# A change to a kernel

A Trainium2 kernel in raw Bass. Each change is traced through the code before it is run; then its result is given, and at the end why.

## The inputs

The reference program's inputs, by name, type and shape:

~~~text
x: float32 [512, 512]
src: int32 [8704]
dst: int32 [8704]
edge_type_4: int32 [8704]
edge_weight: float32 [8704]
L0_gnn_Wqkv: float32 [1536, 512]
L0_gnn_bqkv: float32 [1536]
L0_gnn_Wo: float32 [512, 512]
L0_gnn_bo: float32 [512]
L0_gnn_W1: float32 [512, 512]
L0_gnn_b1: float32 [512]
L0_gnn_g1: float32 [512]
L0_gnn_beta1: float32 [512]
L0_gnn_g2: float32 [512]
L0_gnn_beta2: float32 [512]
L1_gnn_W: float32 [512, 512]
L1_gnn_b: float32 [512]
L2_gnn_self_W: float32 [512, 512]
L2_gnn_self_b: float32 [512]
L2_gnn_rel_W: float32 [4, 512, 512]
L2_gnn_rel_b: float32 [4, 512]
L2_gnn_ln1_w: float32 [512]
L2_gnn_ln1_b: float32 [512]
L2_gnn_W1: float32 [512, 1024]
L2_gnn_b1: float32 [1024]
L2_gnn_W2: float32 [1024, 512]
L2_gnn_b2: float32 [512]
L2_gnn_ln2_w: float32 [512]
L2_gnn_ln2_b: float32 [512]
L3_gnn_Wq: float32 [512, 512]
L3_gnn_Wk: float32 [512, 512]
L3_gnn_Wv: float32 [512, 512]
L3_gnn_Wo: float32 [512, 512]
L3_gnn_ln1_g: float32 [512]
L3_gnn_ln1_b: float32 [512]
L3_gnn_ln2_g: float32 [512]
L3_gnn_ln2_b: float32 [512]
L3_gnn_W1: float32 [512, 256]
L3_gnn_b1: float32 [256]
L3_gnn_W2: float32 [256, 512]
L3_gnn_b2: float32 [512]
~~~

## The kernel

This version passes the check below. Parts that the changes do not touch are left out, as marked.

~~~python
from contextlib import ExitStack
import numpy as np
import concourse.bass as bass
from concourse import mybir
F32, F32R = mybir.dt.float32, mybir.dt.float32r
F16, BF16 = mybir.dt.float16, mybir.dt.bfloat16
I32, U32, U16 = mybir.dt.int32, mybir.dt.uint32, mybir.dt.uint16
ALU = mybir.AluOpType
ACT = mybir.ActivationFunctionType
AX_X = mybir.AxisListType.X
P = 128
N = 512
D = 512
# ... lines 14 to 29 stand in the diff
MASK = 1e9
# ... lines 31 to 37 stand in the diff
           + [("w3_q", K, D), ("w3_k", K, D), ("w3_v", K, D), ("w3_o", K, D), ("w3_1", K, D // 2), ("w3_2", K // 2, D)])
W = {name: n for n, (name, _, _) in enumerate(WEIGHTS)}
QUARTERS = [(n, k) for n, (_, ks, _) in enumerate(WEIGHTS) for k in range(ks)]
def psum_plan():
# ... lines 42 to 47 left out
            use(("score", a, m), m % 3)
            use(("probT", a, m), 3 + m % 3)
        for p in range(HEADS // 2):
            use(("mix", a, p), 6 + p % 2)
# ... lines 52 to 58 stand in the diff
    for s in range(3):
        for b in range(8):
            use(("counts", s, b), b)
    attention(0)
    tiles("o0", 0)
    tiles("turn0", 4)
    tiles("countsT", 0)
# ... lines 66 to 84 left out
    tiles("o3", 0)
    tiles("turn4", 4)
    tiles("hid3", 0, 2)
    tiles("f3", 4)
    return plan
PLAN = psum_plan()
# ... lines 91 to 98 stand in the diff
        def sb(name, shape, dt):
            return ctx.enter_context(nc.sbuf_tensor(name, shape, dt))
        def region(*phases):
            made = {}
            for phase in phases[:-1]:
                with ExitStack() as c:
                    for name, shape, dt in phase:
                        made[name] = c.enter_context(nc.sbuf_tensor(name, shape, dt))
            for name, shape, dt in phases[-1]:
                made[name] = sb(name, shape, dt)
            return made
        def sem(name):
# ... lines 111 to 131 stand in the diff
        std = sb("std", [P, 40], F32)
        rstd = sb("rstd", [P, 40], F32)
        peak = sb("peak", [P, 2 * ITEMS], F32)
        total = sb("total", [P, 2 * ITEMS], F32)
# ... lines 136 to 183 stand in the diff
            eng.wait_ge(full[b], n + 1)
        def wait_freed(eng, name):
            b, n = PLAN[name]
            eng.wait_ge(free[b], n + 1)
        def frees(ins, name):
            ins.then_inc(free[PLAN[name][0]], 1)
            return ins
        def ps(name):
            return bank[PLAN[name][0]]
        def chainer(eng, semaphore):
            count = [0]
            def link(ins):
                count[0] += 1
                ins.then_inc(semaphore, 1)
                eng.wait_ge(semaphore, count[0])
            return link
        block = ctx.enter_context(nc.Block())
        def piece(n, k):
            name, _, width = WEIGHTS[n]
            return weights[name][k * P:(k + 1) * P, :]
# ... lines 204 to 222 stand in the diff
                    eng.wait_ge(s["w_low"], q - 2)
                width = WEIGHTS[n][2]
# ... lines 225 to 237 stand in the diff
                eng.dma_start(out.rearrange("(i p) d -> p i d", p=P)[:, i, :], x[:, i, :]).then_inc(s["stored"], 16)
            eng.wait_ge(s["stored"], 16 * T)
        @block.gpsimd
        def _(pool):
            link = chainer(pool, s["pool_chain"])
            def cast(n):
                name, ks, width = WEIGHTS[n]
                if n >= WSLOTS:
                    before = WEIGHTS[n - WSLOTS][0]
                    if before in W_LAST:
                        wait_full(pool, W_LAST[before])
                    else:
                        pool.wait_ge(s["rel_used"], int(before[-1]) + 1)
# ... lines 251 to 308 stand in the diff
            def residual(L, src, slot, loads, use):
                pool.wait_ge(ld_par[slot], 16 * loads)
                for i in range(T):
                    use(i)
                    pool.tensor_tensor(y[:, i, :], src[:, i, :], par[:, slot, :], ALU.add).then_inc(s["res_ready"], 1)
            residual(1, h, 4, 1, lambda i: pool.wait_ge(s["normed"], i + 1))
            cast(6)
            for i in range(T):
                pool.wait_ge(s["cph_ready"], i + 1)
                pool.tensor_tensor(cpl[:, i, :], call[:, i, :], cph[:, i, :], ALU.subtract).then_inc(s["cpl_ready"], 1)
# ... lines 319 to 340 left out
        def _(pe):
# ... lines 342 to 345 left out
            def finish(mm, name):
                mm.then_inc(full[PLAN[name][0]], 1)
            def product(name, left, right, ks=K, start=True, stop=True):
                for k in range(ks):
# ... lines 350 to 352 left out
                    mm = pe.matmul(ps(name)[:], ah, bh, start=False, stop=stop and k == ks - 1)
                return mm
            def w_ready(n):
                pe.wait_ge(s["w_low"], QUARTERS.index((n, WEIGHTS[n][1] - 1)) + 1)
            def w_tile(n, c=None):
                def get(k):
                    cut = slice(0, WEIGHTS[n][2]) if c is None else slice(c * P, (c + 1) * P)
                    return wh[n % WSLOTS][:, k, cut], wl[n % WSLOTS][:, k, cut]
                return get
            def t_tile(i=None):
                cut = slice(0, N) if i is None else slice(i * P, (i + 1) * P)
                return lambda k: (th[:, k, cut], tl[:, k, cut])
            def chunk(c, total_c, sweep, slot, names, first, last, counted):
# ... lines 366 to 372 stand in the diff
                if not last:
                    mm.then_inc(s[f"hot_used{sweep}"], 1)
            def sweep(w, blocks, before, names):
                for name in names:
                    begin(name)
                for slot in range(RING):
                    chunk(slot, before + slot + 1, w, slot, names, slot == 0, False, True)
                with pe.Fori(1, blocks - 1) as b:
                    for slot in range(RING):
                        chunk(None, b * RING + (before + slot + 1), w, slot, names, False, False, True)
                for slot in range(RING):
                    c = (blocks - 1) * RING + slot
                    chunk(c, before + c + 1, w, slot, names, False, slot == RING - 1, True)
# ... lines 386 to 391 left out
            def rows(name, w, ready, ks=K):
# ... lines 393 to 397 left out
            def turn(t, src, ln):
                for i in range(T):
                    pe.wait_ge(s["normed"], 4 * ln + i + 1)
                    begin((f"turn{t}", i))
                    for f in range(K):
                        mm = pe.transpose(ps((f"turn{t}", i))[:, f * P:(f + 1) * P], src[:, i, f * P:(f + 1) * P], ident[:])
                    finish(mm, (f"turn{t}", i))
            def attention(a, base):
# ... lines 406 to 408 left out
                for m in range(ITEMS + 5):
# ... lines 410 to 415 left out
                    if 2 <= m < ITEMS + 2:
# ... lines 417 to 419 left out
                        for j in range(T):
                            mm = pe.transpose(ps(("probT", a, t))[:, j * P:(j + 1) * P], sp[:, t % 4, j * P:(j + 1) * P], ident[:])
                        finish(mm, ("probT", a, t))
                    t = m - 4
                    if t >= 0 and t % (2 * T) == 2 * T - 1:
# ... lines 425 to 428 left out
                        begin(name)
                        for j in range(T):
                            for e in range(2):
                                hd = 2 * p + e
# ... lines 433 to 446 stand in the diff
            rows("o0", 3, tt(4))
            turn(0, h, 0)
            for i in range(T):
                begin(("countsT", i))
                pe.wait_ge(s["call_ready"], T)
                for j in range(T):
                    mm = pe.transpose(ps(("countsT", i))[:, j * P:(j + 1) * P], call[:, j, i * P:(i + 1) * P], ident[:])
# ... lines 454 to 457 left out
            for f in range(K):
                begin(("z1", f))
                cut = slice(f * P, (f + 1) * P)
# ... lines 461 to 464 left out
            def gathered(r):
                pe.wait_ge(s["countl_ready"], T * (r + 1))
                for f in range(K):
                    begin(("z2", r, f))
                    cut = slice(f * P, (f + 1) * P)
# ... lines 470 to 472 left out
                for k in range(T):
                    pe.matmul(ps(("z2", r, 4))[:], ones[:], countl[:, k, :], start=k == 0, stop=False)
                    mm = pe.matmul(ps(("z2", r, 4))[:], ones[:], counth[:, k, :], start=False, stop=k == T - 1)
                finish(mm, ("z2", r, 4))
            def spread(r):
                w_ready(7 + r)
                pe.wait_ge(s["zh_ready"], K * (r + 1))
                pe.wait_ge(s["zl_ready"], K * (r + 1))
                for i in range(T):
# ... lines 482 to 484 left out
                    cut = slice(i * P, (i + 1) * P)
                    mm = product(name, lambda k: (zh[:, r % 2, k, cut], zl[:, r % 2, k, cut]), w_tile(7 + r), K, start=r == 0, stop=False)
                mm.then_inc(s["rel_used"], 1)
# ... lines 488 to 497 left out
            pe.wait_ge(s["ld_rel"], 64)
# ... lines 499 to 510 left out
            for i in range(T):
                name, cut = ("f2", i), slice(i * P, (i + 1) * P)
# ... lines 513 to 525 left out
            for i in range(T):
                name, cut = ("f3", i), slice(i * P, (i + 1) * P)
# ... lines 528 to 530 left out
        def _(act):
            link = chainer(act, s["act_chain"])
            def load_par(slot, name):
                act.dma_start(par[:, slot, :], rows_of[name].to_broadcast([P, D])).then_inc(ld_par[slot], 16)
            def high(name, dst, semaphore):
                wait_full(act, name)
                act.copy(dst, ps(name)[:]).then_inc(semaphore, 1)
            def turned(t):
                for i in range(T):
                    wait_full(act, (f"turn{t}", i))
                    act.copy(th[:, :, i * P:(i + 1) * P], ps((f"turn{t}", i))[:].rearrange("p (f n) -> p f n", f=K)).then_inc(s["th_ready"], 1)
# ... lines 542 to 546 left out
            def attention(a, base):
                for m in range(ITEMS + 3):
                    if m < ITEMS:
                        act.wait_ge(s["peaked"], base + m + 1)
                        c = base + m
                        act.activation(sp[:, m % 4, :], sp[:, m % 4, :], ACT.Exp, bias=peak[:, c:c + 1], scale=-1.0,
                                       accum_out=total[:, c:c + 1]).then_inc(s["exped"], 1)
                    t = m - 3
                    if t >= 0:
# ... lines 556 to 559 left out
                        frees(act.copy(probT[:, hd % 4, :, i * P:(i + 1) * P],
                                       ps(("probT", a, t))[:].rearrange("p (j n) -> p j n", j=T)), ("probT", a, t))
                        wait_freed(act, ("probT", a, t))
                        act.sem_inc(s["probT_ready"], 1)
                    if m >= 12 and (m - 12) % (2 * T) == 0:
                        mixed(a, (m - 12) // (2 * T))
# ... lines 566 to 590 stand in the diff
                    if c:
                        act.wait_ge(s["unpacked"], 8 * c)
                    frees(act.copy(packed[:, i, :], ps(("counts", c, i))[:]), ("counts", c, i))
                for i in range(T):
                    for pair in range(2):
                        n = 8 * c + 2 * i + pair
                        slot = 2 * (i % 2) + pair
                        wait_freed(act, ("counts", c, 4 * pair + i))
# ... lines 599 to 602 left out
                        act.activation(hi[:, slot, :], hi[:, slot, :], ACT.Identity, bias=const[:, 2:3]).then_inc(s["hi_ready"], 1)
# ... lines 604 to 608 left out
            for i in range(T):
                act.wait_ge(s["log_in"], i + 1)
                act.activation(logc[:, i, :], logc[:, i, :], ACT.Ln).then_inc(s["log_ready"], 1)
# ... lines 612 to 615 left out
            for i in range(T):
                act.copy(cph[:, i, :], call[:, i, :]).then_inc(s["cph_ready"], 1)
            act.wait_ge(s["res_ready"], 8)
# ... lines 619 to 634 left out
            for i in range(T):
                act.wait_ge(s["normed"], 4 * 3 + i + 1)
                act.copy(rowh2[:, i, :], x[:, i, :]).then_inc(s["rowh_ready"], 1)
            def count_high(r):
                if r:
                    wait_full(act, ("z2", r - 1, 4))
                for i in range(T):
                    act.copy(counth[:, i, :], counts[:, r // 2, r % 2, i, :]).then_inc(s["counth_ready"], 1)
            def z_high(r):
# ... lines 644 to 648 left out
                if r == 0:
                    act.wait_ge(s["deg_zero"], 2)
                frees(act.copy(deg_rows[32 * r:32 * r + 1, :], ps(("z2", r, 4))[32 * r:32 * r + 1, :]), ("z2", r, 4))
                wait_freed(act, ("z2", r, 4))
                act.sem_inc(s["degr_ready"], 1)
# ... lines 654 to 673 left out
            act.wait_ge(s["res_ready"], 16)
# ... lines 675 to 682 left out
            for f in range(K):
                wait_freed(act, ("k3", f))
                act.sem_inc(s["k_ready"], 1)
# ... lines 686 to 688 left out
            for f in range(2):
# ... lines 690 to 692 left out
                act.copy(hidh[:, f, :], hidden[:, f, :]).then_inc(s["hidh_ready"], 1)
# ... lines 694 to 696 left out
        def _(dve):
            link = chainer(dve, s["dve_chain"])
            def low(name, dst, highs, count, done):
# ... lines 700 to 702 left out
                dve.sem_inc(done, 1)
            def turned(t, n):
                for i in range(T):
                    cut = slice(i * P, (i + 1) * P)
# ... lines 707 to 716 left out
            def apply(L, i, t, gain=None, shift=None, to=None):
# ... lines 718 to 720 left out
                if gain is None:
                    dve.tensor_scalar(to, t, mv[:, c, 0:1], rstd[:, c:c + 1], ALU.subtract, ALU.mult).then_inc(s["normed"], 1)
# ... lines 723 to 726 left out
            def apply_and_add(L, gain, shift):
                for i in range(T):
                    apply(L, i, y[:, i, :], gain, shift)
                    dve.wait_ge(s["normed"], 4 * L + i + 1)
                    link(dve.tensor_tensor(y[:, i, :], y[:, i, :], x[:, i, :], ALU.add))
# ... lines 732 to 803 stand in the diff
                frees(dve.tensor_tensor(v[:, i, :], ps(("v0", i))[:], par[:, 0, :], ALU.add), ("v0", i))
                wait_freed(dve, ("v0", i))
                dve.sem_inc(s["v_ready"], 1)
            def unpack(c, i, n_ready, tile):
                for pair in range(2):
# ... lines 809 to 812 left out
                    if c:
                        dve.tensor_tensor(pk, pk, lo, ALU.add).then_inc(s["digits_added"], 1)
                        dve.wait_ge(s["digits_added"], n_ready + (pair - 8))
                        dve.scalar_tensor_tensor(out=lo, in0=hi[:, slot, :], scalar=-BASE, in1=pk, op0=ALU.mult, op1=ALU.add)
                        dve.tensor_tensor(up, up, hi[:, slot, :], ALU.add).then_inc(s["unpacked"], 1)
                    else:
                        dve.scalar_tensor_tensor(out=lo, in0=hi[:, slot, :], scalar=-BASE, in1=pk, op0=ALU.mult, op1=ALU.add)
                        dve.tensor_copy(up, hi[:, slot, :]).then_inc(s["unpacked"], 1)
            before = 0
            for c in range(3):
                w = 1 + c
                if c == 0:
# ... lines 825 to 842 stand in the diff
                        dve.wait_ge(s["unpacked"], 8 * c)
                    frees(dve.tensor_copy(packed[:, 4 + i, :], ps(("counts", c, 4 + i))[:]), ("counts", c, 4 + i))
            for i in range(T):
                unpack(2, i, 16 + 2 * i + 1, i)
            def attention(a, base, mask):
                for m in range(ITEMS + 1):
                    if m < ITEMS:
# ... lines 850 to 853 left out
                        if m == 0:
                            dve.wait_ge(s["bias_loaded" if a == 0 else "bias3_ready"], 16 if a == 0 else T)
# ... lines 856 to 858 left out
                        dve.sem_inc(s["peaked"], 1)
                    if m >= 1:
# ... lines 861 to 864 left out
                        if mask is None:
                            ins = dve.tensor_scalar(sp[:, t % 4, :], sp[:, t % 4, :], scale[:, c:c + 1], None, ALU.mult)
                        else:
                            ins = dve.tensor_scalar(sp[:, t % 4, :], sp[:, t % 4, :], scale[:, c:c + 1], mask(t % T), ALU.mult, ALU.mult)
                        ins.then_inc(s["scaled"], 1)
# ... lines 870 to 880 left out
            for i in range(T):
# ... lines 882 to 884 left out
                dve.sem_inc(s["call_ready"], 1)
            for i in range(T):
                dve.wait_ge(s["res_ready"], i + 1)
# ... lines 888 to 895 left out
            for i in range(T):
# ... lines 897 to 899 left out
                dve.sem_inc(s["log_in"], 1)
# ... lines 901 to 904 left out
                dve.sem_inc(s["deg_ready"], 1)
# ... lines 906 to 914 left out
            for i in range(T):
                cut = slice(i * P, (i + 1) * P)
# ... lines 917 to 978 left out
            def hid_low(f, count):
                dve.wait_ge(s["hidh_ready"], count)
                dve.tensor_tensor(hidl[:, f, :], hidden[:, f % 4, :], hidh[:, f, :], ALU.subtract).then_inc(s["hidl_ready"], 1)
            for f in range(8):
                hid_low(f, f + 1)
            for i in range(T):
                dve.wait_ge(s["res_ready"], 12 + i + 1)
# ... lines 986 to 991 left out
            for f in range(K):
# ... lines 993 to 995 left out
                dve.sem_inc(s["q_ready"], 1)
            for i in range(T):
# ... lines 998 to 1000 left out
                dve.sem_inc(s["v_ready"], 1)
# ... lines 1002 to 1012 left out
            for i in range(T):
                dve.wait_ge(s["res_ready"], 16 + i + 1)
# ... lines 1015 to 1019 left out
def kernel(**inputs):
# ... lines 1021 to 1024 left out
    def give(name, a):
        a = np.ascontiguousarray(a)
        arrays[name] = a
        return nc.dram_tensor(name, a.shape, mybir.dt.from_np(a.dtype), kind="ExternalInput").ap()
# ... lines 1029 to 1034 stand in the diff
        weights[f"w0_{part}"] = qkv[:, n * D:(n + 1) * D]
    weights["w0_o"] = give("w0_o", get["L0_gnn_Wo"].T)
    weights["w0_1"] = give("w0_1", get["L0_gnn_W1"].T)
    weights["w1"] = give("w1", get["L1_gnn_W"])
    weights["w2_self"] = give("w2_self", get["L2_gnn_self_W"])
    rel = give("w2_rel", get["L2_gnn_rel_W"])
# ... lines 1041 to 1050 left out
    rows_of = {name: give(name, row(a)) for name, a in {
        "b0_v": get["L0_gnn_bqkv"][2 * D:], "b0_o": get["L0_gnn_bo"], "b0_1": get["L0_gnn_b1"],
        "g0_1": get["L0_gnn_g1"], "c0_1": get["L0_gnn_beta1"], "g0_2": get["L0_gnn_g2"], "c0_2": get["L0_gnn_beta2"],
        "b1": get["L1_gnn_b"], "b2_self": get["L2_gnn_self_b"], "b2_2": get["L2_gnn_b2"],
        "g2_1": get["L2_gnn_ln1_w"], "c2_1": get["L2_gnn_ln1_b"], "g2_2": get["L2_gnn_ln2_w"], "c2_2": get["L2_gnn_ln2_b"],
        "b3_2": get["L3_gnn_b2"], "g3_1": get["L3_gnn_ln1_g"], "c3_1": get["L3_gnn_ln1_b"],
# ... lines 1057 to 1070 stand in the diff
~~~

## The check

Each version is built for the chip and then run in the instruction-level simulator with its race detector on. The run must end, and the outputs must be finite and agree with the reference within bounds. A version can fail by a data race, a semaphore race, a deadlock, NaN or inf, wrong values, a read of memory that it has not written, or a refusal by the build. The simulator fills memory that was never written with NaN and refuses most reads of bytes that still belong to an earlier tile.

## Change 1, to the kernel above

~~~diff
--- before.py
+++ after.py
@@ -14,16 +14,17 @@
 T = N // P
 K = D // P
 E = 8704
-ROW = 70
-ROWS = -(-E // ROW)
-LAST = E - (ROWS - 1) * ROW
+CHUNKS = E // P
+WINDOW = 3
+GROUP = 4
 CELLS = N * N
 HEADS = 8
 HD = D // HEADS
 ITEMS = HEADS * T
-RING = 5
-TBLOCKS = ROW // RING
-CBLOCKS = (4, 5, 5)
+RING = 4
+TBLOCKS = CHUNKS // RING
+CBLOCKS = (5, 6, 6)
+STATIC = 52
 BASE = 4096.0
 MID = 1600.0
 ROUND = 12582912.0
@@ -31,7 +32,8 @@
 OUT_OF_RANGE = float(2 ** 20)
 EPS = 1e-5
 WSLOTS = 3
-assert max(CBLOCKS) * RING * ROWS < 4096 and sum(CBLOCKS) == TBLOCKS
+assert E == CHUNKS * P and max(CBLOCKS) * RING * P < 4096 and sum(CBLOCKS) == TBLOCKS
+assert RING == GROUP and STATIC + (CBLOCKS[0] - 1) * RING == CHUNKS
 WEIGHTS = ([("w0_q", K, D), ("w0_k", K, D), ("w0_v", K, D), ("w0_o", K, D), ("w0_1", K, D), ("w1", K, D), ("w2_self", K, D)]
            + [(f"w2_rel{r}", K, D) for r in range(4)]
            + [("w2_1a", K, D), ("w2_1b", K, D), ("w2_2a", K, D), ("w2_2b", K, D)]
@@ -52,7 +54,6 @@
     def tiles(name, first, n=4):
         for i in range(n):
             use((name, i), first + i % 4)
-    tiles("rows", 0)
     tiles("q0", 4)
     tiles("k0", 0)
     tiles("v0", 4)
@@ -91,8 +92,8 @@
 W_LAST = {"w0_q": ("q0", 3), "w0_k": ("k0", 3), "w0_v": ("v0", 3), "w0_o": ("o0", 3), "w0_1": ("f0", 3), "w1": ("g1", 3),
           "w2_self": ("self2", 3), "w2_1a": ("hid2", 3), "w2_1b": ("hid2", 7), "w2_2a": ("f2", 3), "w2_2b": ("f2", 3),
           "w3_q": ("q3", 3), "w3_k": ("k3", 3), "w3_v": ("v3", 3), "w3_o": ("o3", 3), "w3_1": ("hid3", 1), "w3_2": ("f3", 3)}
-def build(nc, x0, x0t, edges, edge_w, weights, rows_of, cols_of, rel_b, ident_d, iota_d, later_d, power_d, out):
-    sums_dram = nc.dram_tensor("row_sums", (CELLS, 1), F32, kind="Internal").ap()
+def build(nc, x0, x0t, edges, edge_rows, edge_w, weights, rows_of, cols_of, rel_b, ident_d, iota_d, later_d, out):
+    keys_dram = nc.dram_tensor("edge_keys", (1, E), F32, kind="Internal").ap()
     bias_dram = nc.dram_tensor("edge_bias", (CELLS, 1), F32, kind="Internal").ap()
     by_tile = lambda d: d.rearrange("(i p n) o -> p i (n o)", i=T, p=P)
     with ExitStack() as ctx:
@@ -111,21 +112,17 @@
             return ctx.enter_context(nc.semaphore(name))
         bank = [ctx.enter_context(nc.psum_tensor(f"bank{b}", [P, 512], F32)) for b in range(8)]
         ident = sb("ident", [P, P], F32)
-        iota = sb("iota", [P, N], F16)
+        iota = sb("iota", [P, 2 * N], F16)
         const = sb("const", [P, 4], F32)
-        power = sb("power", [P, 2], F32)
-        ei = sb("ei", [P, 3, ROW], I32)
-        ef = sb("ef", [P, 3, ROW], F32)
-        ew = sb("ew", [P, ROW], F32)
-        key = sb("key", [P, ROW], F32)
-        keyt = sb("keyt", [P, ROW], F32)
-        own = sb("own", [P, ROW], F32)
-        own_power = sb("own_power", [P, ROW], F32)
-        digit = sb("digit", [P, 2, ROW], F32)
-        pack = sb("pack", [P, 2, ROW], F32)
-        cell_at = sb("cell_at", [P, ROW], U32)
-        got = sb("got", [P, ROW], F32)
-        spare = sb("spare", [P, 2, ROW], F32)
+        ef = sb("ef", [P, 3, CHUNKS], F32)
+        ew = sb("ew", [P, CHUNKS], F32)
+        ewn = sb("ewn", [P, CHUNKS], F32)
+        key = sb("key", [P, CHUNKS], F32)
+        dup = sb("dup", [P, CHUNKS], F32)
+        high_pair = sb("high_pair", [P, CHUNKS], F32)
+        pair_dst = sb("pair_dst", [P, CHUNKS], F32)
+        digit = sb("digit", [P, CHUNKS], F32)
+        cell_at = sb("cell_at", [P, CHUNKS], U32)
         cols = sb("cols", [P, 18], F32)
         stats = sb("stats", [P, 8, 6], F32)
         mv = sb("mv", [P, 40, 2], F32)
@@ -136,48 +133,50 @@
         scale = sb("scale", [P, 2 * ITEMS], F32)
         deg = sb("deg", [P, 6, T], F32)
         ones = sb("ones", [P, P], F32R)
-        rel_rows = sb("rel_rows", [P, D], F32)
-        deg_rows = sb("deg_rows", [P, N], F32)
         wh = [sb(f"wh{s}", [P, K, D], F32R) for s in range(WSLOTS)]
         wl = [sb(f"wl{s}", [P, K, D], F32R) for s in range(WSLOTS)]
         wraw = sb("wraw", [P, 3, D], F32)
-        counts = sb("counts", [P, 2, 2, T, N], U16)
         nbias = sb("nbias", [P, T, N], F32)
-        x = sb("x", [P, T, D], F32)
-        h = sb("h", [P, T, D], F32)
+        xh = region([("keyb", [P, E + (WINDOW - 1) * P], F32)],
+                    [("counts", [P, 2, 2, T, N], U16), ("x", [P, T, D], F32), ("h", [P, T, D], F32),
+                     ("rel_rows", [P, D], F32), ("deg_rows", [P, N], F32)])
+        keyb, counts, x, h, rel_rows, deg_rows = (xh[k] for k in ("keyb", "counts", "x", "h", "rel_rows", "deg_rows"))
         y = sb("y", [P, T, D], F32)
         th = sb("th", [P, K, N], F32R)
         tl = sb("tl", [P, K, N], F32R)
         par = sb("par", [P, 6, D], F32)
-        ab = region([("same", [P, ROW, ROW], F16), ("later", [P, ROW, ROW], F16)],
+        ab = region([("ei", [P, 3, CHUNKS], I32), ("er", [CHUNKS, 2, P], I32), ("row_key", [CHUNKS, P], F32)],
                     [("rowh1", [P, T, D], F32R), ("rowl1", [P, T, D], F32R)],
                     [("rowh2", [P, T, D], F32R), ("rowl2", [P, T, D], F32R), ("counth", [P, T, N], F32R), ("countl", [P, T, N], F32R)],
                     [("gap", [P, 24 * 256], F32), ("hidden", [P, 4, N], F32)],
-                    [("gap0", [P, 24 * 256], F32), ("sums", [P, T, N], F32)],
                     [("gap1", [P, 24 * 256], F32), ("hi", [P, 4, N], F32)],
                     [("gap2", [P, 24 * 256], F32), ("logc", [P, T, N], F32)],
                     [("qT", [P, K, N], F32), ("kT", [P, K, N], F32), ("v", [P, T, D], F32), ("sp", [P, 4, N], F32)])
-        cc = region([("hot", [P, RING, 3, N], BF16), ("packed", [P, 8, N], F32)],
+        cc = region([("hot", [P, RING, 3, N], BF16), ("packed", [P, 8, N], F32), ("later", [P, WINDOW * P], F16), ("eq", [P, GROUP, WINDOW * P], F16)],
                     [("call", [P, T, N], F32), ("cph", [P, T, N], F32R), ("cpl", [P, T, N], F32R)],
                     [("hidh", [P, 8, N], F32R), ("hidl", [P, 8, N], F32R)],
                     [("zh", [P, 2, K, N], F32R), ("zl", [P, 2, K, N], F32R)],
                     [("probT", [P, 4, T, N], F32)])
-        same, later, sums, hi, logc, hidden = (ab[k] for k in ("same", "later", "sums", "hi", "logc", "hidden"))
+        hi, logc, hidden = (ab[k] for k in ("hi", "logc", "hidden"))
         qT, kT, v, sp = (ab[k] for k in ("qT", "kT", "v", "sp"))
         rowh1, rowl1, rowh2, rowl2, counth, countl = (ab[k] for k in ("rowh1", "rowl1", "rowh2", "rowl2", "counth", "countl"))
         hot, packed, call, cph, cpl = (cc[k] for k in ("hot", "packed", "call", "cph", "cpl"))
+        later, eq = cc["later"], cc["eq"]
+        ei, er, row_key = ab["ei"], ab["er"], ab["row_key"]
         zh, zl, hidh, hidl, probT = (cc[k] for k in ("zh", "zl", "hidh", "hidl", "probT"))
         full = [sem(f"full{b}") for b in range(8)]
         free = [sem(f"free{b}") for b in range(8)]
         s = {n: sem(n) for n in (
-            "ld_edge", "ld_const", "ld_xt", "ld_x", "ld_w0", "ld_w1", "ld_w2", "cast0", "cast1", "w_low", "ld_rel", "ld_cols",
-            "dve_chain", "act_chain", "pool_chain", "edge_pad", "w_pad", "keys", "edges_float", "own_done",
-            "hot_ready", "hot_used0", "hot_used1", "hot_used2", "hot_used3",
-            "x_high", "x_low", "res_ready", "sums_out", "sums_stored", "gathered", "picked", "bias_init", "bias_cleared", "scattered", "bias_loaded",
+            "ld_edge", "ld_rows", "ld_ew", "ld_iota", "ld_later", "ld_ident", "ld_xt", "ld_x", "ld_w0", "ld_w1", "ld_w2", "cast0", "cast1", "w_low", "ld_rel", "ld_cols",
+            "dve_chain", "act_chain", "pool_chain", "row_keys", "keys_stored", "tail_keys", "dups", "placed", "dups_done", "w_high",
+            "hot_ready", "hot_used1", "hot_used2", "hot_used3",
+            "x_high", "x_low", "res_ready", "bias_init", "bias_cleared", "bias_loaded",
             "hi_ready", "unpacked", "digits_added", "q_ready", "k_ready", "v_ready", "peaked", "exped", "scaled", "probT_ready",
             "th_ready", "tl_ready", "var", "dev", "normed", "const_ready", "call_ready", "log_in", "log_ready", "deg_ready", "root", "dinv",
             "bias3_ready", "cph_ready", "cpl_ready", "rowh_ready", "rowl_ready", "counth_ready", "countl_ready",
             "zh_ready", "zl_ready", "rel_used", "hid_ready", "hidh_ready", "hidl_ready", "degr_ready", "deg_zero", "call_loops", "stored")}
+        ld_keys = [sem(f"ld_keys{k}") for k in range(4)]
+        scattered = [sem(f"scattered{k}") for k in range(WINDOW)]
         ld_par = [sem(f"ld_par{k}") for k in range(6)]
         def wait_full(eng, name):
             b, n = PLAN[name]
@@ -204,19 +203,9 @@
         @block.sync
         def _(sp_):
             eng = sp_
-            eng.wait_ge(s["edge_pad"], 1)
-            for a in range(3):
-                eng.dma_start(ei[0:ROWS - 1, a, :], edges[a, 0:(ROWS - 1) * ROW].rearrange("(p j) -> p j", j=ROW)).then_inc(s["ld_edge"], 16)
-                eng.dma_start(ei[ROWS - 1:ROWS, a, 0:LAST], edges[a, (ROWS - 1) * ROW:E].rearrange("(p j) -> p j", p=1)).then_inc(s["ld_edge"], 16)
-            eng.dma_start(iota[:], iota_d.to_broadcast([P, N])).then_inc(s["ld_const"], 16)
-            eng.dma_start(power[:], power_d).then_inc(s["ld_const"], 16)
-            eng.dma_start(later[:].rearrange("p a b -> p (a b)"), later_d.to_broadcast([P, ROW * ROW])).then_inc(s["ld_const"], 16)
-            eng.dma_start(ident[:], ident_d).then_inc(s["ld_const"], 16)
-            eng.wait_ge(s["w_pad"], 1)
-            eng.dma_start(ew[0:ROWS - 1, :], edge_w[0:(ROWS - 1) * ROW].rearrange("(p j) -> p j", j=ROW)).then_inc(s["ld_edge"], 16)
-            eng.dma_start(ew[ROWS - 1:ROWS, 0:LAST], edge_w[(ROWS - 1) * ROW:E].rearrange("(p j) -> p j", p=1)).then_inc(s["ld_edge"], 16)
+            eng.dma_start(er[:], edge_rows.rearrange("a c p -> c a p")).then_inc(s["ld_rows"], 16)
+            eng.dma_start(ei[:], edges.rearrange("a p c -> p a c")).then_inc(s["ld_edge"], 16)
             eng.dma_start(y[:], x0t.rearrange("(k p) n -> p k n", p=P)).then_inc(s["ld_xt"], 16)
-            eng.dma_start(cols[:], cols_of).then_inc(s["ld_cols"], 16)
             def raw(q):
                 n, k = QUARTERS[q]
                 if q >= 3:
@@ -225,13 +214,21 @@
                 eng.dma_start(wraw[:, q % 3, 0:width], piece(n, k)).then_inc(s[f"ld_w{q % 3}"], 16)
             for q in range(3):
                 raw(q)
-            eng.dma_start(x[:], x0.rearrange("(i p) d -> p i d", p=P)).then_inc(s["ld_x"], 16)
+            eng.dma_start(later[:], later_d).then_inc(s["ld_later"], 16)
+            eng.dma_start(ew[:], edge_w).then_inc(s["ld_ew"], 16)
+            eng.dma_start(cols[:], cols_of).then_inc(s["ld_cols"], 16)
+            eng.dma_start(iota[:], iota_d.to_broadcast([P, 2 * N])).then_inc(s["ld_iota"], 16)
+            for q in range(3, 12):
+                raw(q)
+            eng.dma_start(ident[:], ident_d).then_inc(s["ld_ident"], 16)
             for slot, name in ((0, "b0_v"), (1, "b0_o"), (2, "g0_1"), (3, "c0_1"), (4, "b0_1"), (5, "g0_2")):
                 eng.dma_start(par[:, slot, :], rows_of[name].to_broadcast([P, D])).then_inc(ld_par[slot], 16)
+            eng.wait_ge(s["dups_done"], 1)
+            eng.dma_start(x[:], x0.rearrange("(i p) d -> p i d", p=P)).then_inc(s["ld_x"], 16)
             eng.wait_ge(s["deg_zero"], 1)
             for r in range(4):
                 eng.dma_start(rel_rows[32 * r:32 * r + 1, :], rel_b[r:r + 1, :]).then_inc(s["ld_rel"], 16)
-            for q in range(3, len(QUARTERS)):
+            for q in range(12, len(QUARTERS)):
                 raw(q)
             for i in range(T):
                 eng.wait_ge(s["normed"], 4 * 9 + i + 1)
@@ -251,58 +248,41 @@
                 pool.dma_start(wh[n % WSLOTS][:, 0:ks, 0:width], weights[name].rearrange("(k p) d -> p k d", p=P)).then_inc(s[f"cast{n % 2}"], 16)
             def low(n):
                 _, ks, width = WEIGHTS[n]
-                pool.wait_ge(s[f"cast{n % 2}"], 16 * (n // 2 + 1))
+                if n >= 3:
+                    pool.wait_ge(s[f"cast{n % 2}"], 16 * (n // 2 - (0 if n % 2 else 1)))
                 for k in range(ks):
                     q = QUARTERS.index((n, k))
                     pool.wait_ge(s[f"ld_w{q % 3}"], 16 * (q // 3 + 1))
+                    if n < 3:
+                        pool.wait_ge(s["w_high"], q + 1)
                     pool.tensor_tensor(wl[n % WSLOTS][:, k, 0:width], wraw[:, q % 3, 0:width], wh[n % WSLOTS][:, k, 0:width],
                                        ALU.subtract).then_inc(s["w_low"], 1)
-            cast(0)
-            cast(1)
             pool.memset(nbias[:], MASK).then_inc(s["bias_init"], 1)
             pool.wait_ge(s["bias_init"], 1)
             for i in range(T):
                 link(pool.affine_select(out=nbias[:, i, :], in_=nbias[:, i, :], pattern=[[-1, N]], compare_op=ALU.not_equal,
                                         fill=0.0, base=P * i, channel_multiplier=1))
             pool.dma_start(by_tile(bias_dram), nbias[:]).then_inc(s["bias_cleared"], 16)
-            for k in range(K):
-                pool.wait_ge(s["x_high"], k + 1)
-                pool.tensor_tensor(tl[:, k, :], y[:, k, :], th[:, k, :], ALU.subtract).then_inc(s["x_low"], 1)
             low(0)
-            cast(2)
             low(1)
             low(2)
+            pool.wait_ge(s["bias_cleared"], 16)
+            for c in range(CHUNKS):
+                if c % GROUP == 0:
+                    pool.wait_ge(s["placed"], c // GROUP + 1)
+                if c >= WINDOW:
+                    pool.wait_ge(scattered[c % WINDOW], 16 * (c // WINDOW))
+                pool.indirect_dma_start(out=bias_dram, out_offset=bass.IndirectOffsetOnAxis(ap=cell_at[:, c:c + 1], axis=0),
+                                        in_=ewn[:, c:c + 1], in_offset=None,
+                                        bounds_check=CELLS - 1, oob_is_err=False).then_inc(scattered[c % WINDOW], 16)
+            for k in range(WINDOW):
+                pool.wait_ge(scattered[k], 16 * len(range(k, CHUNKS, WINDOW)))
+            pool.dma_start(nbias[:], by_tile(bias_dram)).then_inc(s["bias_loaded"], 16)
             pool.wait_ge(s["ld_x"], 16)
             pool.wait_ge(ld_par[1], 16)
             pool.wait_ge(s["x_low"], K)
             for i in range(T):
                 pool.tensor_tensor(y[:, i, :], x[:, i, :], par[:, 1, :], ALU.add).then_inc(s["res_ready"], 1)
-            pool.wait_ge(s["sums_out"], T)
-            pool.dma_start(by_tile(sums_dram), sums[:]).then_inc(s["sums_stored"], 16)
-            pool.wait_ge(s["keys"], 1)
-            pool.wait_ge(s["sums_stored"], 16)
-            for j in range(ROW):
-                pool.indirect_dma_start(out=got[0:ROWS, j:j + 1], out_offset=None, in_=sums_dram,
-                                        in_offset=bass.IndirectOffsetOnAxis(ap=cell_at[0:ROWS, j:j + 1], axis=0),
-                                        bounds_check=CELLS - 1, oob_is_err=False).then_inc(s["gathered"], 16)
-            pool.wait_ge(s["gathered"], 16 * ROW)
-            pool.wait_ge(s["own_done"], 1)
-            r_ = slice(0, ROWS)
-            link(pool.tensor_scalar(spare[r_, 0, :], got[r_], power[r_, 1:2], None, ALU.is_lt))
-            link(pool.tensor_tensor(spare[r_, 0, :], spare[r_, 0, :], own[r_], ALU.mult))
-            link(pool.tensor_scalar(spare[r_, 0, :], spare[r_, 0, :], -OUT_OF_RANGE, OUT_OF_RANGE, ALU.mult, ALU.add))
-            link(pool.tensor_scalar(spare[r_, 1, :], key[r_], 0.0, 2 * OUT_OF_RANGE, ALU.is_lt, ALU.mult))
-            link(pool.tensor_tensor(spare[r_, 0, :], spare[r_, 0, :], spare[r_, 1, :], ALU.add))
-            link(pool.tensor_tensor(spare[r_, 0, :], spare[r_, 0, :], key[r_], ALU.add))
-            link(pool.tensor_copy(cell_at[r_], spare[r_, 0, :]))
-            link(pool.tensor_scalar(ew[r_], ew[r_], -1.0, None, ALU.mult))
-            pool.wait_ge(s["bias_cleared"], 16)
-            for j in range(ROW):
-                pool.indirect_dma_start(out=bias_dram, out_offset=bass.IndirectOffsetOnAxis(ap=cell_at[0:ROWS, j:j + 1], axis=0),
-                                        in_=ew[0:ROWS, j:j + 1], in_offset=None,
-                                        bounds_check=CELLS - 1, oob_is_err=False).then_inc(s["scattered"], 16)
-            pool.wait_ge(s["scattered"], 16 * ROW)
-            pool.dma_start(nbias[:], by_tile(bias_dram)).then_inc(s["bias_loaded"], 16)
             for n in (3, 4, 5):
                 cast(n)
                 low(n)
@@ -366,7 +346,7 @@
                 pe.wait_ge(s["hot_ready"], total_c)
                 for n, name in enumerate(names):
                     i, kind = n % T, n // T
-                    mm = pe.matmul(ps(name)[:], hot[0:ROWS, slot, 0, i * P:(i + 1) * P], hot[0:ROWS, slot, 1 + kind, :],
+                    mm = pe.matmul(ps(name)[:], hot[:, slot, 0, i * P:(i + 1) * P], hot[:, slot, 1 + kind, :],
                                    start=first, stop=last, skip_group_check=True)
                     if last:
                         finish(mm, name)
@@ -433,14 +413,14 @@
                                 mm = pe.matmul(ps(name)[HD * e:HD * e + HD, :], v[:, j, hd * HD:(hd + 1) * HD],
                                                probT[:, hd % 4, j, :], start=j == 0, stop=j == T - 1, skip_group_check=True)
                         finish(mm, name)
-            sweep(0, TBLOCKS, 0, [("rows", i) for i in range(T)])
             columns("q0", 0, lambda i: pe.wait_ge(s["x_low"], K))
             columns("k0", 1, lambda i: None)
             rows("v0", 2, lambda i: None)
-            before = TBLOCKS * RING
+            before = 0
             for c in range(3):
                 sweep(1 + c, CBLOCKS[c], before, [("counts", c, b) for b in range(8)])
                 before += CBLOCKS[c] * RING
+            pe.wait_ge(s["ld_ident"], 16)
             attention(0, 0)
             tt = lambda n: (lambda i: (pe.wait_ge(s["th_ready"], n), pe.wait_ge(s["tl_ready"], n)))
             tti = lambda n: (lambda i: (pe.wait_ge(s["th_ready"], n + i + 1), pe.wait_ge(s["tl_ready"], n + i + 1)))
@@ -566,25 +546,27 @@
                 mixed(a, HEADS // 2 - 1)
             def mixed(a, p):
                 high(("mix", a, p), th[:, p, :], s["th_ready"])
+            act.wait_ge(s["row_keys"], 1)
+            act.dma_start(keys_dram.rearrange("o (c p) -> (o c) p", p=P), row_key[:]).then_inc(s["keys_stored"], 16)
             act.wait_ge(s["ld_xt"], 16)
             for k in range(K):
                 act.copy(th[:, k, :], y[:, k, :]).then_inc(s["x_high"], 1)
+            act.wait_ge(s["keys_stored"], 16)
+            for k in range(4):
+                cut = slice(k * E // 4, (k + 1) * E // 4)
+                act.dma_start(keyb[:, cut], keys_dram[:, cut].to_broadcast([P, E // 4])).then_inc(ld_keys[k], 16)
+            for q in range(12):
+                n, k = QUARTERS[q]
+                act.wait_ge(s[f"ld_w{q % 3}"], 16 * (q // 3 + 1))
+                act.copy(wh[n][:, k, :], wraw[:, q % 3, :]).then_inc(s["w_high"], 1)
             act.wait_ge(s["const_ready"], 1)
-            for i in (0, 1):
-                wait_full(act, ("rows", i))
-                frees(act.copy(sums[:, i, :], ps(("rows", i))[:]), ("rows", i))
-            for i in (0, 1):
-                wait_freed(act, ("rows", i))
-                act.sem_inc(s["sums_out"], 1)
             act.wait_ge(s["ld_cols"], 16)
-            act.wait_ge(s["own_done"], 1)
             for f in range(K):
                 wait_full(act, ("k0", f))
                 frees(act.activation(kT[:, f, :], ps(("k0", f))[:], ACT.Identity, bias=cols[:, 4 + f:5 + f]), ("k0", f))
             for f in range(K):
                 wait_freed(act, ("k0", f))
                 act.sem_inc(s["k_ready"], 1)
-            act.wait_ge(s["sums_stored"], 16)
             for c in range(3):
                 for i in range(T):
                     wait_full(act, ("counts", c, i))
@@ -732,72 +714,71 @@
                     moments(L + 1, i, y[:, i, :])
                 for i in range(T):
                     apply(L + 1, i, y[:, i, :], to=x[:, i, :])
-            link(dve.memset(ei[:], -1))
-            dve.sem_inc(s["edge_pad"], 1)
-            link(dve.memset(ew[:], 0.0))
-            dve.sem_inc(s["w_pad"], 1)
             for n, value in enumerate((EPS, ROUND, -ROUND, -MID / BASE)):
                 link(dve.memset(const[:, n:n + 1], value))
             dve.sem_inc(s["const_ready"], 1)
-            link(dve.memset(rel_rows[:], 0.0))
-            dve.sem_inc(s["deg_zero"], 1)
-            link(dve.memset(deg_rows[:], 0.0))
-            dve.sem_inc(s["deg_zero"], 1)
             link(dve.memset(ones[:].bitcast(F32), 1.0))
-            r_ = slice(0, ROWS)
-            dve.wait_ge(s["ld_edge"], 128)
-            dve.wait_ge(s["ld_const"], 64)
+            link(dve.memset(keyb[:, E:], -1.0))
+            dve.wait_ge(s["ld_rows"], 16)
+            dve.scalar_tensor_tensor(out=row_key[:], in0=er[:, 1, :], scalar=float(N), in1=er[:, 0, :], op0=ALU.mult, op1=ALU.add)\
+                .then_inc(s["row_keys"], 1)
+            dve.wait_ge(s["ld_edge"], 16)
             link(dve.tensor_copy(ef[:], ei[:]))
             src, dst, typ = ef[:, 0, :], ef[:, 1, :], ef[:, 2, :]
             link(dve.scalar_tensor_tensor(out=key[:], in0=dst, scalar=float(N), in1=src, op0=ALU.mult, op1=ALU.add))
-            link(dve.scalar_tensor_tensor(out=keyt[:], in0=src, scalar=float(N), in1=dst, op0=ALU.mult, op1=ALU.add))
-            link(dve.tensor_scalar(cell_at[:], keyt[:], 0.0, None, ALU.max))
-            dve.sem_inc(s["keys"], 1)
-            link(dve.tensor_tensor(same[:], key[:].unsqueeze(2).to_broadcast([P, ROW, ROW]),
-                                   key[:].unsqueeze(1).to_broadcast([P, ROW, ROW]), ALU.is_equal))
-            link(dve.tensor_tensor(same[:], same[:], later[:], ALU.mult))
-            link(dve.tensor_reduce(own[:], same[:], AX_X, ALU.max))
-            link(dve.tensor_scalar(own[:], own[:], -1.0, 1.0, ALU.mult, ALU.add))
-            dve.sem_inc(s["own_done"], 1)
-            link(dve.tensor_scalar(own_power[:], own[:], power[:, 0:1], None, ALU.mult))
-            def build_chunk(j, slot, kinds):
-                dve.tensor_scalar(hot[r_, slot, 0, :], iota[r_, :], ef[r_, 0, bass.ts(j, 1)], None, ALU.is_equal)
-                for n, weight in enumerate(kinds):
-                    ins = dve.tensor_scalar(hot[r_, slot, 1 + n, :], iota[r_, :], ef[r_, 1, bass.ts(j, 1)], weight(j), ALU.is_equal, ALU.mult)
-                ins.then_inc(s["hot_ready"], 1)
-            last_row = [lambda j: own_power[r_, bass.ts(j, 1)]]
-            by_type = [lambda j, n=n: pack[r_, n, bass.ts(j, 1)] for n in range(2)]
-            for slot in range(RING):
-                build_chunk(slot, slot, last_row)
-            with dve.Fori(1, TBLOCKS) as b:
+            link(dve.tensor_scalar(high_pair[:], typ, 2.0, None, ALU.is_ge))
+            link(dve.scalar_tensor_tensor(out=pair_dst[:], in0=high_pair[:], scalar=float(N), in1=dst, op0=ALU.mult, op1=ALU.add))
+            link(dve.scalar_tensor_tensor(out=digit[:], in0=high_pair[:], scalar=-2.0, in1=typ, op0=ALU.mult, op1=ALU.add))
+            link(dve.tensor_scalar(digit[:], digit[:], BASE - 1.0, 1.0, ALU.mult, ALU.add))
+            for k in range(K):
+                dve.wait_ge(s["x_high"], k + 1)
+                dve.tensor_tensor(tl[:, k, :], y[:, k, :], th[:, k, :], ALU.subtract).then_inc(s["x_low"], 1)
+            dve.wait_ge(s["ld_ew"], 16)
+            link(dve.tensor_scalar(ewn[:], ew[:], -1.0, None, ALU.mult))
+            dve.wait_ge(s["ld_later"], 16)
+            def later_same(c, k):
+                return dve.scalar_tensor_tensor(out=eq[:, k, :], in0=keyb[:, bass.ds(c * P, WINDOW * P)], scalar=key[:, bass.ds(c, 1)],
+                                                in1=later[:], op0=ALU.is_equal, op1=ALU.mult, accum_out=dup[:, bass.ds(c, 1)])
+            def place(c, group):
+                for k in range(GROUP):
+                    ins = later_same(c + k, k)
+                ins.then_inc(s["dups"], 1)
+                dve.wait_ge(s["dups"], group + 1)
+                dve.scalar_tensor_tensor(out=cell_at[:, bass.ds(c, GROUP)], in0=dup[:, bass.ds(c, GROUP)], scalar=OUT_OF_RANGE,
+                                         in1=key[:, bass.ds(c, GROUP)], op0=ALU.mult, op1=ALU.add).then_inc(s["placed"], 1)
+            def place_some(first, last):
+                for c in range(first, last, GROUP):
+                    need = min((c + GROUP + WINDOW - 1) * P - 1, E - 1) // (E // 4)
+                    had = min((c + WINDOW - 1) * P - 1, E - 1) // (E // 4) if c else -1
+                    for piece in range(had + 1, need + 1):
+                        dve.wait_ge(ld_keys[piece], 16)
+                    place(c, c // GROUP)
+            def build_chunk(j, slot):
+                dve.tensor_scalar(hot[:, slot, 0, :], iota[:, 0:N], ef[:, 0, bass.ds(j, 1)], None, ALU.is_equal)
+                dve.tensor_scalar(hot[:, slot, 1:3, :].rearrange("p a n -> p (a n)"), iota[:], pair_dst[:, bass.ds(j, 1)],
+                                  digit[:, bass.ds(j, 1)], ALU.is_equal, ALU.mult).then_inc(s["hot_ready"], 1)
+            def first_block(sweep, names, blocks, before):
+                n = blocks[sweep - 1] * RING if sweep else 0
                 for slot in range(RING):
-                    dve.wait_ge(s["hot_used0"], b * RING + (slot - RING + 1))
-                    build_chunk(b * RING + slot, slot, last_row)
-            for n in range(2):
-                for d in range(2):
-                    link(dve.tensor_scalar(digit[:, d, :], typ, float(2 * n + d), BASE if d else 1.0, ALU.is_equal, ALU.mult))
-                link(dve.tensor_tensor(pack[:, n, :], digit[:, 0, :], digit[:, 1, :], ALU.add))
-            def first_block(sweep, names, blocks, before):
-                n = blocks[sweep - 1] * RING
-                for slot in range(RING):
-                    if slot < RING - 1:
-                        dve.wait_ge(s[f"hot_used{sweep - 1}"], n - RING + slot + 1)
+                    if sweep == 0:
+                        pass
+                    elif slot < RING - 1:
+                        dve.wait_ge(s[f"hot_used{sweep}"], n - RING + slot + 1)
                     else:
                         wait_full(dve, names[-1])
-                    build_chunk(before + slot, slot, by_type)
-            blocks = (TBLOCKS,) + CBLOCKS
-            first_block(1, [("rows", T - 1)], blocks, 0)
-            for i in (2, 3):
-                wait_full(dve, ("rows", i))
-                frees(dve.tensor_copy(sums[:, i, :], ps(("rows", i))[:]), ("rows", i))
-                wait_freed(dve, ("rows", i))
-                dve.sem_inc(s["sums_out"], 1)
+                    build_chunk(before + slot, slot)
+            place_some(0, 16)
             for f in range(K):
                 wait_full(dve, ("q0", f))
-                dve.wait_ge(s["ld_cols"], 16)
+                if f == 0:
+                    dve.wait_ge(s["ld_cols"], 16)
                 frees(dve.tensor_scalar(qT[:, f, :], ps(("q0", f))[:], cols[:, f:f + 1], -HD ** -0.5, ALU.add, ALU.mult), ("q0", f))
                 wait_freed(dve, ("q0", f))
                 dve.sem_inc(s["q_ready"], 1)
+            place_some(16, 36)
+            dve.wait_ge(s["ld_iota"], 16)
+            first_block(0, None, CBLOCKS, 0)
+            place_some(36, STATIC)
             dve.wait_ge(ld_par[0], 16)
             for i in range(T):
                 wait_full(dve, ("v0", i))
@@ -825,18 +806,28 @@
                     with dve.Fori(1, CBLOCKS[0]) as b:
                         for slot in range(RING):
                             dve.wait_ge(s["hot_used1"], b * RING + (slot - RING + 1))
-                            build_chunk(b * RING + slot, slot, by_type)
+                            build_chunk(b * RING + slot, slot)
+                        place(b * RING + (STATIC - RING), b + (STATIC // GROUP - 1))
+                    dve.sem_inc(s["dups_done"], 1)
+                    link(dve.memset(rel_rows[:], 0.0))
+                    dve.sem_inc(s["deg_zero"], 1)
+                    link(dve.memset(deg_rows[:], 0.0))
+                    dve.sem_inc(s["deg_zero"], 1)
                 else:
                     with dve.Fori(0, 2) as g:
                         for odd in range(2):
                             for slot in range(RING):
                                 at = (1 + odd) * RING + slot
                                 dve.wait_ge(s[f"hot_used{w}"], g * (2 * RING) + (at - RING + 1))
-                                build_chunk(g * (2 * RING) + (before + at), slot, by_type)
+                                build_chunk(g * (2 * RING) + (before + at), slot)
                             unpack(c - 1, odd, g * 4 + (8 * (c - 1) + 2 * odd + 1), g * 2 + odd)
+                    for slot in range(RING):
+                        at = 5 * RING + slot
+                        dve.wait_ge(s[f"hot_used{w}"], at - RING + 1)
+                        build_chunk(before + at, slot)
                 before += CBLOCKS[c] * RING
                 if c < 2:
-                    first_block(w + 1, [("counts", c, 7)], blocks, before)
+                    first_block(c + 1, [("counts", c, 7)], CBLOCKS, before)
                 for i in range(T):
                     wait_full(dve, ("counts", c, 4 + i))
                     if c:
@@ -1029,6 +1020,7 @@
     get = {name: np.asarray(a) for name, a in inputs.items()}
     column = lambda a: a.reshape(-1, P).T
     row = lambda a: a.reshape(1, D)
+    by_chunk = lambda a: a.reshape(CHUNKS, P).T
     weights = {}
     qkv = give("w0_qkv", get["L0_gnn_Wqkv"].T)
     for n, part in enumerate("qkv"):
@@ -1057,14 +1049,11 @@
         "g3_2": get["L3_gnn_ln2_g"], "c3_2": get["L3_gnn_ln2_b"]}.items()}
     cols_of = give("cols_in", np.concatenate([column(get["L0_gnn_bqkv"][:2 * D]), column(get["L2_gnn_b1"]), column(get["L3_gnn_b1"])], axis=1))
     ident_d = give("ident_in", np.eye(P, dtype=np.float32))
-    iota_d = give("iota_in", np.arange(N, dtype=np.float16)[None])
-    later_d = give("later_in", np.triu(np.ones((ROW, ROW), np.float16), 1).reshape(1, -1))
-    power = np.ones((P, 2), np.float32)
-    power[:ROWS, 0] = [4.0 ** (p - 62) for p in range(ROWS)]
-    power[:ROWS, 1] = [2 * 4.0 ** (p - 62) for p in range(ROWS)]
-    power_d = give("power_in", power)
+    iota_d = give("iota_in", np.arange(2 * N, dtype=np.float16)[None])
+    later_d = give("later_in", np.triu(np.ones((P, WINDOW * P), np.float16), 1))
     out = nc.dram_tensor("result", (N, D), F32, kind="ExternalOutput").ap()
     build(nc, give("x0", get["x"]), give("x0t", get["x"].T),
-          give("edges_in", np.stack([get["src"], get["dst"], get["edge_type_4"]])), give("edge_w", get["edge_weight"]),
-          weights, rows_of, cols_of, give("rel_b", get["L2_gnn_rel_b"]), ident_d, iota_d, later_d, power_d, out)
+          give("edges_in", np.stack([by_chunk(get[name]) for name in ("src", "dst", "edge_type_4")])),
+          give("edge_rows", np.stack([get[name].reshape(CHUNKS, P) for name in ("src", "dst")])), give("edge_w", by_chunk(get["edge_weight"])),
+          weights, rows_of, cols_of, give("rel_b", get["L2_gnn_rel_b"]), ident_d, iota_d, later_d, out)
     return run_bass_kernel_spmd(nc, [arrays], core_ids=[0]).results[0]["result"]
~~~

### Trace

**Step 1. Hunks in order.**
- Constants: 68 chunks of 128 edges, WINDOW 3, GROUP 4, RING 4, CBLOCKS (5, 6, 6), STATIC 52.
- PSUM plan: the "rows" tiles go.
- `keys_dram` replaces `sums_dram`.
- SBUF: edge tiles become [P, 68]; `keyb` shares space with `counts`, `x`, `h`, `rel_rows`, `deg_rows`; `ei`, `er`, `row_key` alias `qT`; `later`, `eq` alias `probT`.
- Semaphores: `ld_keys`, `scattered[3]`, `dups`, `placed`, `dups_done`, `w_high` and separate load semaphores.
- Sync queue: reordered loads, `x` after `dups_done`.
- Pool: casts 0 to 2 removed, scatter by window. PE: sweep 0 removed, `ld_ident` wait added. ACT: key DMAs, `w_high` copies. DVE: duplicate search, one wide hot write, new block counts. Host arrays follow.

**Step 2. Region sizes.** An earlier phase larger than the last would run over later tensors. `keyb` is (8704 + 256)·4 = 35840 bytes. Its last phase is 16384 + 8192 + 8192 + 2048 + 2048 = 36864. In `cc`, 12288 + 16384 + 768 + 3072 = 32512, against `probT` at 32768. In `ab`, 816 + 1024 + 512 is tiny against 32768. `hi` stays at 24576, over `sp`. `iota` grows 1024 bytes, while `pack`, `spare`, `got` and others disappear. All fit.

**Step 3. Layout of the keys.** `er` is [68, 2, 128], with src in row 0 and dst in row 1. `row_key = er[:, 1, :] * 512 + er[:, 0, :]` lands at DRAM index c·128 + p. `by_chunk` puts edge c·128 + p at partition p, column c, and `key` is dst·512 + src. The two agree, and the old scatter also used `key`. The largest key, 262143, is exact in fp32.

**Step 4. Does `keyb` arrive before it is read?** Group c reads up to (c + 6)·128 − 1. At c = 0 this is 767, piece 0. At c = 12 it is 2303, piece 1. `had` at c = 16 is the same 2303, so no piece is skipped. At c = 48 it is 6911, piece 3, so all four are waited for before the loop. Chunk 67 ends at 67·128 + 384 = 8960; the last 256 elements are the linked memset of -1.0. Every read is covered.

**Step 5. Duplicates and the scatter.** `later` is 1 where q > p: later edges of the chunk and all of the next two. A match makes `dup` at least 1, and `dup·2^20 + key` exceeds `CELLS - 1`. Chunk c waits `scattered[c % 3] >= 16 * (c // 3)`: for c = 3 that is 16, chunk 0 landed; for c = 67, slot 1, 352, meaning 22 scatters, the last of them chunk 64. So c, c−1 and c−2 may be in flight, exactly the range in which duplicates are removed; farther ones are ordered and the later edge wins. The Trainium skill's DMA page warns that two DMAs in flight on one semaphore can fill each other's count. Here each slot's semaphore has one in flight. Final counts 368, 368, 352 cover everything before `nbias` is reloaded.

**Step 6. DVE hazards in `place`.** The skill's VectorE page says a same-engine read after write is unsafe without a semaphore. The fourth `later_same` increments `dups`, and `wait_ge(dups, group + 1)` stands before `dup` is read. The four write distinct `eq` slots and `dup` columns; the next group's reuse follows that wait. Static groups are 0 to 12. In the loop b = 1 gives c = 52, group 13, and b = 4 gives c = 64, group 16. Pool's last need is 17, which matches. `ewn` is linked before any `placed`.

**Step 7. Overwriting aliases.** Could `x` land on `keyb` early? Sync waits `dups_done`, incremented after the last `dups` wait. `rel_rows` and `deg_rows` memsets follow it, and `counts` is first written in the c = 1 pass. Does `qT` overwrite `row_key` while its DMA reads? ACT issues the `ld_keys` loads only after `keys_stored >= 16`, and `place_some(0, 16)` waits for the first two of them before `qT`. The `er` and `ei` reads finished before through `row_keys` and `link`. `probT` is written only after the counts.

**Step 8. Hot tiles.** `digit` becomes 1 or 4096, exact in bf16. `pair_dst` is dst or 512 + dst, and `iota` to 1023 is exact in fp16. This equals the two former writes. Sweep 1: chunks 0 to 3 by `first_block(0)`, then b = 1 to 4 waiting `hot_used1 >= 4b + slot − 3`. Sweep 2: chunks 4 to 19 in the g loop, 20 to 23 after it, first wait 17. `first_block(1)` waits 17, 18, 19 and then bank 7 full; 20 chunks leave 19 increments. `first_block(2)` waits 21, 22, 23 and the same. The sum is 20 + 24 + 24 = 68. Unpack trips remain four. One digit counts at most 6·4·128 = 3072, below 4096.

**Step 9. Weights.** ACT copies `wraw` to `wh`; pool waits `w_high >= q + 1` and then increments `w_low`. Sync refills after `w_low >= q − 2`, so both readers are finished. PE's `w_ready` reaches ACT's writes through pool. Cast counts now begin at n = 3: 3, 5, 7 give 16, 32, 48 on `cast1`; 4 and 6 give 16 and 32 on `cast0`.
`tl` moves to DVE after `x_high`; pool overwrites `y` only after `x_low >= 4`, which covers ACT's reads too.

**Step 10. Can the queues wait in a ring?** DVE computes `row_key` without waiting on others, except for sync's first load, `ld_rows`; ACT then stores and reloads keys before its weight copies. Cols, iota, `later` and `ew` are queued before raw(3). `par` loads need only `w_low` 9. PE reaches sweep 1 through `w_low` 12, which pool gives before scattering. DVE's `place` in the loop needs `hot_used1` from PE and not pool. Then `dups_done` releases `x`, and raw(12) comes after it, needed only by weight 3. No ring closes.

**Step 11. Removed waits.** `own_done` and `sums_stored` guarded `same`, `later` and `sums` in `ab`, which no longer exist there. `kT` at byte 8192 is above the new small tiles. The "rows" banks vanish from plan, producers and consumers together. `ident` has `ld_ident` before attention. Left-out lines cannot be checked for old names.

**Step 12. Weighing.** No printed line yields a fault. The riskiest access is the unordered scatters into `bias_dram`; the `scattered[c % WINDOW]` wait with the matching three-chunk `later` mask closes it. The remaining doubt is the builder's view of `scalar_tensor_tensor` with `accum_out` and mixed dtypes, whose accumulator is F32. The forecast is a pass.

Verdict before the run: it passes the check (chance of passing: 84 in 100).

### Result

The version passed the check. It also gave the right result on a Trainium2 chip.

## Why change 1 passed

A near version failed with a data race:

~~~text
RaceCondition: Single-core race (core 0)
READ(dup) without proper synchronization with prior op WRITE(dup) which is DVE instruction #121, but this READ is only synchronized with DVE instructions through #111.
[cut]
~~~

From that version to this one:

~~~diff
--- before.py
+++ after.py
@@ -169,5 +169,5 @@
         s = {n: sem(n) for n in (
             "ld_edge", "ld_rows", "ld_ew", "ld_iota", "ld_later", "ld_ident", "ld_xt", "ld_x", "ld_w0", "ld_w1", "ld_w2", "cast0", "cast1", "w_low", "ld_rel", "ld_cols",
-            "dve_chain", "act_chain", "pool_chain", "row_keys", "keys_stored", "tail_keys", "placed", "dups_done", "w_high",
+            "dve_chain", "act_chain", "pool_chain", "row_keys", "keys_stored", "tail_keys", "dups", "placed", "dups_done", "w_high",
             "hot_ready", "hot_used1", "hot_used2", "hot_used3",
             "x_high", "x_low", "res_ready", "bias_init", "bias_cleared", "bias_loaded",
@@ -740,8 +740,9 @@
                 return dve.scalar_tensor_tensor(out=eq[:, k, :], in0=keyb[:, bass.ds(c * P, WINDOW * P)], scalar=key[:, bass.ds(c, 1)],
                                                 in1=later[:], op0=ALU.is_equal, op1=ALU.mult, accum_out=dup[:, bass.ds(c, 1)])
-            def place(c):
+            def place(c, group):
                 for k in range(GROUP):
                     ins = later_same(c + k, k)
-                link(ins)
+                ins.then_inc(s["dups"], 1)
+                dve.wait_ge(s["dups"], group + 1)
                 dve.scalar_tensor_tensor(out=cell_at[:, bass.ds(c, GROUP)], in0=dup[:, bass.ds(c, GROUP)], scalar=OUT_OF_RANGE,
                                          in1=key[:, bass.ds(c, GROUP)], op0=ALU.mult, op1=ALU.add).then_inc(s["placed"], 1)
@@ -752,5 +753,5 @@
                     for piece in range(had + 1, need + 1):
                         dve.wait_ge(ld_keys[piece], 16)
-                    place(c)
+                    place(c, c // GROUP)
             def build_chunk(j, slot):
                 dve.tensor_scalar(hot[:, slot, 0, :], iota[:, 0:N], ef[:, 0, bass.ds(j, 1)], None, ALU.is_equal)
@@ -807,5 +808,5 @@
                             dve.wait_ge(s["hot_used1"], b * RING + (slot - RING + 1))
                             build_chunk(b * RING + slot, slot)
-                        place(b * RING + (STATIC - RING))
+                        place(b * RING + (STATIC - RING), b + (STATIC // GROUP - 1))
                     dve.sem_inc(s["dups_done"], 1)
                     link(dve.memset(rel_rows[:], 0.0))
~~~

The easiest place to break was the read of `dup` inside `with dve.Fori(1, CBLOCKS[0])`. `place` writes four columns of `dup` through `accum_out` and then reads them to form `cell_at`, on the same engine. The VectorE page says that such a read needs a semaphore.

The near version used `link(ins)`. `chainer` keeps `count[0]` in Python, so the loop body gets one constant wait on `dve_chain`. On the first trip the constant fits; on later trips the semaphore has already reached it, and the wait holds nothing back. The message names WRITE(dup) and a READ synchronized only "through #111" while the write is #121. That the reader is the `cell_at` instruction on a trip after the first is likely; the message names no trip.

The passing version counts groups on a semaphore of its own: `ins.then_inc(s["dups"], 1)`, then `dve.wait_ge(s["dups"], group + 1)`, with `group` equal to `b + (STATIC // GROUP - 1)`. STATIC // GROUP is 13, so the static groups are 0 to 12. Trips b = 1 to 4 give groups 13 to 16 and wait for 14 to 17, a new value each trip. The rule comes from the code (a Python count is frozen in a hardware loop) and from the VectorE page.

The trace in hindsight. Step 6 decided it: it named the hazard on `dup`, quoted `wait_ge(dups, group + 1)` and carried the groups into the loop, b = 1 giving 13 and b = 4 giving 16. It did not say why `link` could not serve there. Step 12 ranked the scatters into `bias_dram` as riskiest, while the near version broke on `dup`. The recount agrees on 35840 against 36864 bytes, 32512 against 32768, scatter totals 368, 368, 352, and 20 + 24 + 24 = 68 chunks. The result settles the doubt about `scalar_tensor_tensor` with `accum_out` and mixed dtypes: it was built and gave the right result on the chip. Step 11 left old names in left-out lines open; the build and the run passed.

To carry over. When same-engine dependent instructions move into a `Fori` body, check that the wait value between them grows with the loop variable by the increments per trip; a helper that counts in Python gives one constant that only the first trip has to wait for.
